# First full version of the fused LoRA-MoE projection and cluster-gated FFN kernel: five hand-synchronised engine programs, split-precision matmuls, staged SBUF and PSUM reuse

A Trainium2 kernel in raw Bass, reviewed for correctness before it was run.

## The reference

~~~python
import numpy as np
import jax
import jax.numpy as jnp
def _softmax(x, axis=-1):
    return jax.nn.softmax(x, axis=axis)
def _gelu(x):
    return jax.nn.gelu(x, approximate=True)
def _silu(x):
    return jax.nn.silu(x)
def _sigmoid(x):
    return jax.nn.sigmoid(x)
def _layernorm(x, axis=-1, eps=1e-05):
    m = jnp.mean(x, axis=axis, keepdims=True)
    v = jnp.var(x, axis=axis, keepdims=True)
    return (x - m) / jnp.sqrt(v + eps)
def _scatter_add(tgt, idx, src, axis=0):
    return tgt.at[idx].add(src)
def _segment_sum(src, seg, n):
    return jax.ops.segment_sum(src, seg, n)
kernel_name = 'mk_adaln_ffn_d1_seqx_r4_1817b6'
def setup_inputs(seed: int=0):
    np.random.seed(seed)
    _w = jnp.asarray
    def _rec_inputs():
        import jax
        import jax.numpy as jnp
        _rk = jax.random.key(seed)
        x = -0.000125 + 0.9999 * jax.random.normal(jax.random.fold_in(_rk, 1), (8, 256, 1024), jnp.float32)
        _lenS = 256 - jax.random.randint(jax.random.fold_in(_rk, 7), (8,), 0, max(1, 256 // 4) + 1, jnp.int32)
        _lenS2 = 256 - jax.random.randint(jax.random.fold_in(_rk, 8), (8,), 0, max(1, 256 // 4) + 1, jnp.int32)
        itok_B_0_7 = jax.random.randint(jax.random.fold_in(_rk, 11), (8,), 0, 8, jnp.int32)
        return (x, itok_B_0_7)
    x, itok_B_0_7 = _rec_inputs()
    def _L0_cond_setup():
        import jax, jax.numpy as jnp
        import numpy as np
        TOP_K = 2
        LANG_BIAS = 5.0
        SCALING = 32.0 / 16.0
        LANGUAGE_PAD_ID = -1
        key = jax.random.key(seed)
        ks = jax.random.split(key, 6)
        B, T, D, O, E, R = (4, 512, 1024, 1024, 8, 16)
        x = jax.random.normal(ks[0], (B, T, D), dtype=jnp.float32)
        language_ids = jax.random.randint(ks[1], (B,), 0, E).astype(jnp.int64)
        W = jax.random.normal(ks[2], (O, D), dtype=jnp.float32) * (1.0 / np.sqrt(D))
        Wr = jax.random.normal(ks[3], (E, D), dtype=jnp.float32) * (1.0 / np.sqrt(D))
        A = jax.random.normal(ks[4], (E, R, D), dtype=jnp.float32) * (1.0 / np.sqrt(D))
        Bm = jax.random.normal(ks[5], (O, R), dtype=jnp.float32) * 0.0
        Bm = jnp.broadcast_to(Bm, (E, O, R)) + jax.random.normal(ks[5], (E, O, R), dtype=jnp.float32) * 0.02
        return {'x': x, 'language_ids': language_ids, 'W': W, 'Wr': Wr, 'A': A, 'B': Bm}
    _L0_cond_all = _L0_cond_setup()
    _L0_cond_in = {k: v for k, v in _L0_cond_all.items() if k in ('W', 'Wr', 'A', 'B')}
    del _L0_cond_all
    def _L0_ffn_setup():
        import jax, jax.numpy as jnp
        import numpy as np
        IN_F = 1024
        OUT_F = 1024
        N_CLUSTERS = 64
        THRESHOLD = 0.01
        TEMPERATURE = 0.1
        BATCH, SEQ = (4, 512)
        key = jax.random.key(seed)
        k1, k2, k3, k4, k5 = jax.random.split(key, 5)
        s = 1.0 / np.sqrt(IN_F)
        return {'input': jax.random.normal(k1, (BATCH, SEQ, IN_F), dtype=jnp.float32), 'weight': jax.random.normal(k2, (OUT_F, IN_F), dtype=jnp.float32) * s, 'bias': jax.random.uniform(k3, (OUT_F,), dtype=jnp.float32, minval=-s, maxval=s), 'centroids': jax.random.normal(k4, (N_CLUSTERS, IN_F), dtype=jnp.float32) * s, 'assignments': jax.random.randint(k5, (OUT_F,), 0, N_CLUSTERS, dtype=jnp.int32)}
    _L0_ffn_all = _L0_ffn_setup()
    _L0_ffn_in = {k: v for k, v in _L0_ffn_all.items() if k in ('weight', 'bias', 'centroids', 'assignments')}
    del _L0_ffn_all
    return {'x': x, 'itok_B_0_7': itok_B_0_7, 'L0_cond_W': _L0_cond_in['W'], 'L0_cond_Wr': _L0_cond_in['Wr'], 'L0_cond_A': _L0_cond_in['A'], 'L0_cond_B': _L0_cond_in['B'], 'L0_ffn_weight': _L0_ffn_in['weight'], 'L0_ffn_bias': _L0_ffn_in['bias'], 'L0_ffn_centroids': _L0_ffn_in['centroids'], 'L0_ffn_assignments': _L0_ffn_in['assignments']}
def reference(x, itok_B_0_7, L0_cond_W, L0_cond_Wr, L0_cond_A, L0_cond_B, L0_ffn_weight, L0_ffn_bias, L0_ffn_centroids, L0_ffn_assignments):
    import jax
    import jax.numpy as jnp
    def _L0_cond_ref(x, language_ids, W, Wr, A, B):
        import jax, jax.numpy as jnp
        import numpy as np
        TOP_K = 2
        LANG_BIAS = 5.0
        SCALING = 32.0 / 16.0
        LANGUAGE_PAD_ID = -1
        base = jnp.einsum('btd,od->bto', x, W)
        E = Wr.shape[0]
        logits = jnp.einsum('btd,ed->bte', x.astype(jnp.float32), Wr.astype(jnp.float32))
        expert_targets = language_ids
        valid = expert_targets >= 0
        tgt = jnp.where(valid, expert_targets, 0)
        bias = jax.nn.one_hot(tgt, E, dtype=logits.dtype) * LANG_BIAS
        bias = jnp.where(valid[:, None], bias, 0.0)
        logits = logits + bias[:, None, :]
        topw, topi = jax.lax.top_k(logits, TOP_K)
        weights = jax.nn.softmax(topw, axis=-1)
        gates = jnp.sum(jax.nn.one_hot(topi, E, dtype=weights.dtype) * weights[..., None], axis=-2)
        gates = gates.astype(x.dtype)
        h = jnp.einsum('btd,erd->bter', x, A)
        lora_out = jnp.einsum('bter,bte,eor->bto', h, gates, B)
        return base + SCALING * lora_out
    def _L0_ffn_ref(input, weight, bias, centroids, assignments):
        import jax, jax.numpy as jnp
        import numpy as np
        IN_F = 1024
        OUT_F = 1024
        N_CLUSTERS = 64
        THRESHOLD = 0.01
        TEMPERATURE = 0.1
        BATCH, SEQ = (4, 512)
        shape = input.shape
        x = input.reshape(-1, shape[-1])
        dots = jax.nn.softmax(x @ centroids.T / TEMPERATURE, axis=-1)
        hits = dots > THRESHOLD
        query_sel = jnp.any(hits, axis=1)
        cluster_sel = jnp.any(hits, axis=0)
        row_sel = cluster_sel[assignments]
        dense = x @ weight.T + bias
        out = jnp.where(query_sel[:, None] & row_sel[None, :], dense, jnp.zeros((), dense.dtype))
        return out.reshape(*shape[:-1], -1)
    x = x + _L0_ffn_ref(_L0_cond_ref(x, itok_B_0_7, L0_cond_W, L0_cond_Wr, L0_cond_A, L0_cond_B), L0_ffn_weight, L0_ffn_bias, L0_ffn_centroids, L0_ffn_assignments)
    return x
_drawn_inputs = setup_inputs
def setup_inputs(seed=0):
    import zlib
    import numpy as np
    out = dict(_drawn_inputs(seed))
    spreads = {}
    factors = {'L0_cond_Wr': 4.992, 'L0_ffn_bias': 4.394}
    for name, (base, spread) in spreads.items():
        noise = np.random.default_rng([zlib.crc32(name.encode()), seed]).standard_normal(out[name].shape)
        drawn = base * np.exp(spread * noise) if base else spread * noise
        out[name] = jnp.asarray(drawn.astype(out[name].dtype))
    for name, factor in factors.items():
        out[name] = (out[name] * factor).astype(out[name].dtype)
    return out
~~~

## The kernel

A first version; none has passed the check yet.

The kernel folds the base projection into the FFN weight (G = WᵀVᵀ) and into the centroids, so each token needs only products with A, Wr, the folded centroids and G. Every operand of these products is split into float32r high and low parts, and each product is taken in three passes to stay close to fp32. Stage 1 builds the folded centroids and transposes V. Stage 2 routes 256 tokens per trip while it builds one block of G, and stage 3 runs the main product with bias, masks and residual. All ordering is by explicit semaphores, and SBUF and PSUM regions are reused between stages.

~~~python
from contextlib import ExitStack
import concourse.bass as bass
from concourse import mybir
ALU = mybir.AluOpType
ACT = mybir.ActivationFunctionType
AX_X = mybir.AxisListType.X
F32 = mybir.dt.float32
F32R = mybir.dt.float32r
BF16 = mybir.dt.bfloat16
I32 = mybir.dt.int32
U32 = mybir.dt.uint32
P = 128
HALF = 512
LANG_BIAS = 5.0
SCALING = 2.0
THRESHOLD = 0.01
TEMPERATURE = 0.1
def adaln_ffn_kernel(nc, x, ids, W, Wr, A, B, V, bias, cent, assign, out):
    NB, S, D = x.shape
    O = W.shape[0]
    E, R, _ = A.shape
    C = cent.shape[0]
    FO = V.shape[0]
    ER = E * R
    T = NB * S
    NT = T // P
    NPAIR = NT // 2
    KD = D // P
    KO = O // P
    NV = FO // P
    AW = ER + E
    AWG = AW + C
    PAIRS_PER_LOOP = 2
    NLOOP = NPAIR // PAIRS_PER_LOOP
    TURN_V = 1
    TURN_PAIR = TURN_V + NV
    TURN_MAIN = TURN_PAIR + NT
    assert S == 2 * P and ER == P and KD == KO == NV == NPAIR == 8 and FO == 2 * HALF and C <= P
    x_t = x.rearrange("b s d -> (b s) d")
    out_t = out.rearrange("b s d -> (b s) d")
    W_t = W.rearrange("(p j) d -> p j d", j=KO)
    B_t = B.rearrange("e (p j) r -> p e (j r)", j=KO)
    def b_view(raw):
        return raw[:].rearrange("p (e a) b -> p e (a b)", e=E)
    def b_raw_view(raw):
        return raw[:].rearrange("p e (j r) -> p j e r", r=R)
    def b_split_view(split):
        return split[:].rearrange("p j (e r) -> p j e r", r=R)
    with ExitStack() as ctx:
        def sb(name, shape, dt, stack=ctx):
            return stack.enter_context(nc.sbuf_tensor(name, shape, dt))
        def sem(name):
            return ctx.enter_context(nc.semaphore(name))
        ident = sb("ident", [P, P], F32)
        aw_hi = sb("aw_hi", [P, KD, AWG], F32R)
        aw_lo = sb("aw_lo", [P, KD, AWG], F32R)
        gb_hi = sb("gb_hi", [P, C], F32R)
        gb_lo = sb("gb_lo", [P, C], F32R)
        xraw = [sb(f"xraw{b}", [P, D], F32) for b in range(2)]
        xt_hi = [sb("xt0_hi", [P, KD, P], F32R), None]
        xt_lo = [sb("xt0_lo", [P, KD, P], F32R), None]
        hgt_all = sb("hgt_all", [P, T], F32)
        onehot_a = sb("onehot_a", [C, FO], BF16)
        iota8 = sb("iota8", [P, E], F32)
        pidx = sb("pidx", [P, 1], F32)
        lang_bias = sb("lang_bias", [P, NB, E], F32)
        ones_b = sb("ones_b", [P, P], BF16)
        hit_sum = sb("hit_sum", [P, 2, C], F32)
        hit_b = sb("hit_b", [P, 2, C], BF16)
        csel = sb("csel", [C, P], BF16)
        qsel = sb("qsel", [P, NT], F32)
        rl = sb("rl", [P, 2, E], F32)
        m8 = sb("m8", [P, 2, 8], F32)
        idx8 = sb("idx8", [P, 2, 8], U32)
        diff = sb("diff", [P, 2], F32)
        e2 = sb("e2", [P, 2], F32)
        den = sb("den", [P, 2], F32)
        wts = sb("wts", [P, 2, 2], F32)
        pick = sb("pick", [P, 2, 2, E], F32)
        gates = sb("gates", [P, 2, E], F32)
        hg = sb("hg", [P, 2, ER], F32)
        mx = sb("mx", [P, 2], F32)
        negb = sb("negb", [P, 2], F32)
        ex = sb("ex", [P, 2, C], F32)
        esum = sb("esum", [P, 2], F32)
        rsum = sb("rsum", [P, 2], F32)
        hits = sb("hits", [P, 2, C], F32)
        with ExitStack() as early:
            a_raw = sb("a_raw", [ER, D], F32, early)
            wr_raw = sb("wr_raw", [E, D], F32, early)
            cent_raw = sb("cent_raw", [C, O], F32, early)
            vraw = [sb(f"vraw{b}", [P, O], F32, early) for b in range(2)]
            ids_raw = sb("ids_raw", [P, NB], I32, early)
            as_raw = sb("as_raw", [C, FO], I32, early)
            as_neg = sb("as_neg", [C, FO], F32, early)
            as_wrap = sb("as_wrap", [C, FO], F32, early)
            as_idx = sb("as_idx", [C, FO], F32, early)
        g_hi = sb("g_hi", [P, KD + 1, FO], F32R)
        g_lo = sb("g_lo", [P, KD + 1, FO], F32R)
        with ExitStack() as middle:
            vt_hi = sb("vt_hi", [P, KO, FO], F32R, middle)
            vt_lo = sb("vt_lo", [P, KO, FO], F32R, middle)
            wraw = [sb(f"wraw{b}", [P, KO, P], F32, middle) for b in range(2)]
            w_hi = [sb(f"w{b}_hi", [P, KO, P], F32R, middle) for b in range(2)]
            w_lo = [sb(f"w{b}_lo", [P, KO, P], F32R, middle) for b in range(2)]
            with ExitStack() as first:
                ct_hi = sb("ct_hi", [P, KO, C], F32R, first)
                ct_lo = sb("ct_lo", [P, KO, C], F32R, first)
            hgt_hi = sb("hgt_hi", [P, 2 * P], F32R, middle)
            hgt_lo = sb("hgt_lo", [P, 2 * P], F32R, middle)
        xt_hi[1] = sb("xt1_hi", [P, KD, P], F32R)
        xt_lo[1] = sb("xt1_lo", [P, KD, P], F32R)
        hx_hi = [sb(f"hx{b}_hi", [P, P], F32R) for b in range(2)]
        hx_lo = [sb(f"hx{b}_lo", [P, P], F32R) for b in range(2)]
        bias_row = sb("bias_row", [P, FO], F32)
        mask_row = sb("mask_row", [P, FO], F32)
        dense = sb("dense", [P, FO], F32)
        masked = [sb(f"masked{b}", [P, FO], F32) for b in range(2)]
        result = [sb(f"result{b}", [P, FO], F32) for b in range(2)]
        ps_turn = ctx.enter_context(nc.psum_tensor("ps_turn", [P, 2, HALF], F32))
        ps_aw = ctx.enter_context(nc.psum_tensor("ps_aw", [P, 2, HALF], F32))
        ps_out = ctx.enter_context(nc.psum_tensor("ps_out", [P, 2, FO], F32))
        ps_g = ps_out[:, 0, :]
        ps_hgt = ps_out[:, 1, 0:2 * P]
        small_landed = sem("small_landed")
        assign_landed = sem("assign_landed")
        bias_landed = sem("bias_landed")
        w_landed = [sem(f"w_landed{b}") for b in range(2)]
        v_landed = [sem(f"v_landed{b}") for b in range(2)]
        x_landed = [sem(f"x_landed{b}") for b in range(2)]
        out_stored = [sem(f"out_stored{b}") for b in range(2)]
        const_ready = sem("const_ready")
        setup_step = sem("setup_step")
        small_turned = sem("small_turned")
        small_hi = sem("small_hi")
        small_lo = sem("small_lo")
        turned = [sem(f"turned{h}") for h in range(2)]
        turn_hi = [sem(f"turn_hi{h}") for h in range(2)]
        turn_lo = [sem(f"turn_lo{h}") for h in range(2)]
        w_hi_done = [sem(f"w_hi_done{b}") for b in range(2)]
        w_lo_done = [sem(f"w_lo_done{b}") for b in range(2)]
        gc_ready = [sem(f"gc_ready{b}") for b in range(2)]
        gc_hi = [sem(f"gc_hi{b}") for b in range(2)]
        gc_lo = [sem(f"gc_lo{b}") for b in range(2)]
        g_ready = [sem(f"g_ready{c}") for c in range(2)]
        g_hi_done = [sem(f"g_hi_done{c}") for c in range(2)]
        g_lo_done = [sem(f"g_lo_done{c}") for c in range(2)]
        aw_ready = [sem(f"aw_ready{c}") for c in range(2)]
        router = sem("router")
        e2_ready = sem("e2_ready")
        gates_ready = sem("gates_ready")
        hg_ready = sem("hg_ready")
        hgt_ready = sem("hgt_ready")
        hgt_stored = sem("hgt_stored")
        hgt_hi_done = sem("hgt_hi_done")
        hgt_lo_done = sem("hgt_lo_done")
        logits_ready = sem("logits_ready")
        soft = sem("soft")
        exp_done = sem("exp_done")
        hit_ready = sem("hit_ready")
        count_ready = sem("count_ready")
        csel_ready = sem("csel_ready")
        mask_ready = sem("mask_ready")
        mask_done = sem("mask_done")
        hx_hi_done = sem("hx_hi_done")
        hx_lo_done = sem("hx_lo_done")
        main_ready = [sem(f"main_ready{b}") for b in range(2)]
        added = [sem(f"added{b}") for b in range(2)]
        masked_done = [sem(f"masked_done{b}") for b in range(2)]
        result_done = [sem(f"result_done{b}") for b in range(2)]
        ROUTER_STEPS = 11
        SOFT_STEPS = 7
        block = ctx.enter_context(nc.Block())
        @block.sync
        def _(sp):
            sp.dma_start(a_raw[:], A.rearrange("e r d -> (e r) d")).then_inc(small_landed, 16)
            sp.dma_start(wr_raw[:], Wr).then_inc(small_landed, 16)
            sp.dma_start(cent_raw[:], cent).then_inc(small_landed, 16)
            def load_w(buf, visit, d):
                sp.wait_ge(w_hi_done[buf], visit)
                sp.wait_ge(w_lo_done[buf], visit)
                sp.dma_start(wraw[buf][:], W_t[:, :, bass.ts(d, P)]).then_inc(w_landed[buf], 16)
            def load_b(buf, visit):
                sp.wait_ge(w_hi_done[buf], visit)
                sp.wait_ge(w_lo_done[buf], visit)
                sp.dma_start(b_view(wraw[buf]), B_t).then_inc(w_landed[buf], 16)
            def load_v(buf, block):
                sp.dma_start(vraw[buf][:], V[bass.ts(block, P), :]).then_inc(v_landed[buf], 16)
            def load_x(buf, tile):
                sp.dma_start(xraw[buf][:], x_t[bass.ts(tile, P), :]).then_inc(x_landed[buf], 16)
            for s in range(2):
                load_w(s, 0, s)
                load_v(s, s)
            sp.dma_start(ids_raw[:], ids.partition_broadcast(P)).then_inc(assign_landed, 16)
            sp.dma_start(as_raw[:], assign.partition_broadcast(C)).then_inc(assign_landed, 16)
            with sp.Fori(1, NLOOP) as i:
                for s in range(2):
                    load_w(s, i, 2 * i + s)
                    sp.wait_ge(turned[1], TURN_V + 2 * i + s - 1)
                    load_v(s, 2 * i + s)
            load_b(0, NLOOP)
            load_w(1, NLOOP, 0)
            load_x(0, 0)
            load_x(1, 1)
            def stage2(i, s, last):
                if last:
                    load_b(1, NLOOP + 4)
                else:
                    load_w(s, NLOOP + 1 + i, 2 * i + s + 1)
                for c in range(2):
                    sp.wait_ge(turned[1], TURN_PAIR + 4 * i + 2 * s + 1 + c)
                    load_x(c, c if last else 4 * i + 2 * s + 2 + c)
            with sp.Fori(0, NLOOP - 1) as i:
                for s in range(2):
                    stage2(i, s, False)
            stage2(NLOOP - 1, 0, False)
            stage2(NLOOP - 1, 1, True)
            sp.wait_ge(g_ready[1], KD + 1)
            sp.dma_start(bias_row[:], bias.partition_broadcast(P)).then_inc(bias_landed, 16)
            def stage3(i, b, last):
                sp.wait_ge(result_done[b], i + 1)
                sp.dma_start(out_t[bass.ts(2 * i + b, P), :], result[b][:]).then_inc(out_stored[b], 16)
                if not last:
                    sp.wait_ge(turned[1], TURN_MAIN + 2 * i + b + 1)
                    load_x(b, 2 * i + 2 + b)
            with sp.Fori(0, NPAIR - 1) as i:
                for b in range(2):
                    stage3(i, b, False)
            for b in range(2):
                stage3(NPAIR - 1, b, True)
            for b in range(2):
                sp.wait_ge(out_stored[b], 16 * NPAIR)
        @block.gpsimd
        def _(pool):
            nc.gpsimd.memset(ident[:], 0.0).then_inc(const_ready, 1)
            pool.wait_ge(const_ready, 1)
            nc.gpsimd.affine_select(out=ident[:], in_=ident[:], compare_op=ALU.not_equal, fill=1.0, base=0,
                                    pattern=[[-1, P]], channel_multiplier=1).then_inc(const_ready, 1)
            nc.gpsimd.iota(iota8[:], [[1, E]], base=0, channel_multiplier=0,
                           allow_small_or_imprecise_dtypes=True).then_inc(const_ready, 1)
            nc.gpsimd.iota(pidx[:], [[0, 1]], base=0, channel_multiplier=1,
                           allow_small_or_imprecise_dtypes=True).then_inc(const_ready, 1)
            nc.gpsimd.memset(ones_b[:], 1.0).then_inc(const_ready, 1)
            with pool.Fori(0, NPAIR) as i:
                for b in range(2):
                    pool.wait_ge(masked_done[b], i + 1)
                    pool.wait_ge(x_landed[b], 16 * (NPAIR + 1 + i))
                    pool.wait_ge(out_stored[b], 16 * i)
                    nc.gpsimd.tensor_tensor(result[b][:], masked[b][:], xraw[b][:],
                                            ALU.add).then_inc(result_done[b], 1)
        @block.scalar
        def _(act):
            def copy(dst, src):
                return nc.scalar.activation(dst, src, ACT.Copy)
            def turn_to(dst_of_half, turn):
                for h in range(2):
                    act.wait_ge(turned[h], turn + 1)
                    copy(dst_of_half(h), ps_turn[:, h, :].rearrange("p (k t) -> p k t", t=P)).then_inc(turn_hi[h], 1)
            def split_w(buf, visit, is_b=False):
                act.wait_ge(w_landed[buf], 16 * (visit + 1))
                if is_b:
                    copy(b_split_view(w_hi[buf]), b_raw_view(wraw[buf])).then_inc(w_hi_done[buf], 1)
                else:
                    copy(w_hi[buf][:], wraw[buf][:]).then_inc(w_hi_done[buf], 1)
            def xt_half(b):
                return lambda h: xt_hi[b][:, 4 * h:4 * h + 4, :]
            turn_to(lambda h: aw_hi[:, 4 * h:4 * h + 4, 0:ER], 0)
            act.wait_ge(small_turned, 2)
            copy(aw_hi[:, :, ER:AW], ps_aw[:, 0, 0:KD * E].rearrange("p (k e) -> p k e", e=E)).then_inc(small_hi, 1)
            copy(ct_hi[:], ps_aw[:, 1, 0:KO * C].rearrange("p (k c) -> p k c", c=C)).then_inc(small_hi, 1)
            def centroid_block(s, visit, dst):
                act.wait_ge(gc_ready[s], visit + 1)
                copy(dst, ps_aw[:, s, 0:C]).then_inc(gc_hi[s], 1)
            with act.Fori(0, NLOOP) as i:
                for s in range(2):
                    act.wait_ge(gc_ready[s], i)
                    split_w(s, i)
                    centroid_block(s, i, aw_hi[:, bass.ds(2 * i + s, 1), AW:AWG].rearrange("p a c -> p (a c)"))
                    turn_to(lambda h: vt_hi[:, 4 * h:4 * h + 4, bass.ts(2 * i + s, P)], TURN_V + 2 * i + s)
            act.wait_ge(gc_ready[0], NLOOP)
            split_w(0, NLOOP, is_b=True)
            centroid_block(0, NLOOP, gb_hi[:])
            act.wait_ge(gc_ready[1], NLOOP)
            split_w(1, NLOOP)
            def g_half(c, m):
                act.wait_ge(g_ready[c], m + 1)
                copy(g_hi[:, bass.ds(m, 1), c * HALF:(c + 1) * HALF].rearrange("p a f -> p (a f)"),
                     ps_g[:, c * HALF:(c + 1) * HALF]).then_inc(g_hi_done[c], 1)
            def stage2(i, s, last):
                n = 2 * i + s
                act.wait_ge(aw_ready[1], n)
                turn_to(xt_half(0), TURN_PAIR + 2 * n)
                act.wait_ge(gc_ready[0], NLOOP + 1)
                act.wait_ge(g_ready[1], n)
                split_w(s, NLOOP + 1 + i, is_b=last)
                act.wait_ge(aw_ready[0], n + 1)
                turn_to(xt_half(0), TURN_PAIR + 2 * n + 1)
                g_half(0, n)
                act.wait_ge(router, ROUTER_STEPS * n + 6)
                nc.scalar.activation(e2[:], diff[:], ACT.Exp).then_inc(e2_ready, 1)
                act.wait_ge(hgt_ready, n + 1)
                copy(hgt_hi[:], ps_hgt).then_inc(hgt_hi_done, 1)
                copy(hgt_all[:, bass.ts(n, 2 * P)], ps_hgt).then_inc(hgt_stored, 1)
                g_half(1, n)
                act.wait_ge(logits_ready, n + 1)
                act.wait_ge(soft, SOFT_STEPS * n + 2)
                for c in range(2):
                    nc.scalar.activation(ex[:, c, :], ps_aw[:, c, AW:AWG], ACT.Exp, bias=negb[:, c:c + 1],
                                         scale=1.0 / TEMPERATURE, accum_out=esum[:, c:c + 1]).then_inc(exp_done, 1)
            with act.Fori(0, NLOOP - 1) as i:
                for s in range(2):
                    stage2(i, s, False)
            stage2(NLOOP - 1, 0, False)
            stage2(NLOOP - 1, 1, True)
            def split_hg(b, tile):
                copy(hx_hi[b][:], hgt_all[:, bass.ts(tile, P)]).then_inc(hx_hi_done, 1)
            act.wait_ge(aw_ready[1], NPAIR)
            turn_to(xt_half(0), TURN_MAIN)
            g_half(0, KD)
            g_half(1, KD)
            act.wait_ge(hgt_stored, NPAIR)
            split_hg(0, 0)
            act.wait_ge(mask_ready, 1)
            copy(mask_row[:].rearrange("p (c f) -> p c f", c=2), ps_aw[:]).then_inc(mask_done, 1)
            with act.Fori(0, NPAIR - 1) as i:
                act.wait_ge(main_ready[1], i)
                turn_to(xt_half(1), TURN_MAIN + 2 * i + 1)
                split_hg(1, 2 * i + 1)
                act.wait_ge(main_ready[0], i + 1)
                turn_to(xt_half(0), TURN_MAIN + 2 * i + 2)
                split_hg(0, 2 * i + 2)
            act.wait_ge(main_ready[1], NPAIR - 1)
            turn_to(xt_half(1), TURN_MAIN + NT - 1)
            split_hg(1, NT - 1)
        @block.vector
        def _(dve):
            def rest(dst, src, hi):
                return nc.vector.tensor_tensor(dst, src, hi.bitcast(F32), ALU.subtract)
            def turn_to(hi_of_half, lo_of_half, turn):
                for h in range(2):
                    dve.wait_ge(turn_hi[h], turn + 1)
                    rest(lo_of_half(h), ps_turn[:, h, :].rearrange("p (k t) -> p k t", t=P),
                         hi_of_half(h)).then_inc(turn_lo[h], 1)
            def split_w(buf, visit, is_b=False):
                dve.wait_ge(w_hi_done[buf], visit + 1)
                if is_b:
                    rest(b_split_view(w_lo[buf]), b_raw_view(wraw[buf]),
                         b_split_view(w_hi[buf])).then_inc(w_lo_done[buf], 1)
                else:
                    rest(w_lo[buf][:], wraw[buf][:], w_hi[buf][:]).then_inc(w_lo_done[buf], 1)
            def turn_x(b, turn):
                turn_to(lambda h: xt_hi[b][:, 4 * h:4 * h + 4, :], lambda h: xt_lo[b][:, 4 * h:4 * h + 4, :], turn)
            turn_to(lambda h: aw_hi[:, 4 * h:4 * h + 4, 0:ER], lambda h: aw_lo[:, 4 * h:4 * h + 4, 0:ER], 0)
            dve.wait_ge(small_hi, 1)
            rest(aw_lo[:, :, ER:AW], ps_aw[:, 0, 0:KD * E].rearrange("p (k e) -> p k e", e=E),
                 aw_hi[:, :, ER:AW]).then_inc(small_lo, 1)
            dve.wait_ge(small_hi, 2)
            rest(ct_lo[:], ps_aw[:, 1, 0:KO * C].rearrange("p (k c) -> p k c", c=C),
                 ct_hi[:]).then_inc(small_lo, 1)
            def centroid_block(s, visit, hi, lo):
                dve.wait_ge(gc_hi[s], visit + 1)
                rest(lo, ps_aw[:, s, 0:C], hi).then_inc(gc_lo[s], 1)
            with dve.Fori(0, NLOOP) as i:
                for s in range(2):
                    split_w(s, i)
                    centroid_block(s, i, aw_hi[:, bass.ds(2 * i + s, 1), AW:AWG].rearrange("p a c -> p (a c)"),
                                   aw_lo[:, bass.ds(2 * i + s, 1), AW:AWG].rearrange("p a c -> p (a c)"))
                    turn_to(lambda h: vt_hi[:, 4 * h:4 * h + 4, bass.ts(2 * i + s, P)],
                            lambda h: vt_lo[:, 4 * h:4 * h + 4, bass.ts(2 * i + s, P)], TURN_V + 2 * i + s)
            split_w(0, NLOOP, is_b=True)
            centroid_block(0, NLOOP, gb_hi[:], gb_lo[:])
            dve.wait_ge(const_ready, 5)
            dve.wait_ge(assign_landed, 32)
            nc.vector.memset(hit_sum[:], 0.0).then_inc(setup_step, 1)
            nc.vector.tensor_tensor(lang_bias[:], ids_raw[:].unsqueeze(2).broadcast_to([P, NB, E]),
                                    iota8[:].unsqueeze(1).broadcast_to([P, NB, E]),
                                    ALU.is_equal).then_inc(setup_step, 1)
            nc.vector.tensor_scalar(as_neg[:], as_raw[:], 0.0, float(C), ALU.is_lt, ALU.mult).then_inc(setup_step, 1)
            dve.wait_ge(setup_step, 3)
            nc.vector.tensor_scalar(lang_bias[:], lang_bias[:], LANG_BIAS, None, ALU.mult).then_inc(setup_step, 1)
            nc.vector.tensor_tensor(as_wrap[:], as_raw[:], as_neg[:], ALU.add).then_inc(setup_step, 1)
            dve.wait_ge(setup_step, 5)
            nc.vector.tensor_scalar(as_idx[:], as_wrap[:], 0.0, float(C - 1), ALU.max, ALU.min).then_inc(setup_step, 1)
            dve.wait_ge(setup_step, 6)
            nc.vector.tensor_scalar(onehot_a[:], as_idx[:], pidx[0:C, :], None, ALU.is_equal).then_inc(setup_step, 1)
            dve.wait_ge(setup_step, 7)
            split_w(1, NLOOP)
            def g_half(c, m):
                dve.wait_ge(g_hi_done[c], m + 1)
                at = (slice(None), bass.ds(m, 1), slice(c * HALF, (c + 1) * HALF))
                rest(g_lo[at].rearrange("p a f -> p (a f)"), ps_g[:, c * HALF:(c + 1) * HALF],
                     g_hi[at].rearrange("p a f -> p (a f)")).then_inc(g_lo_done[c], 1)
            def route(n):
                base = ROUTER_STEPS * n
                dve.wait_ge(aw_ready[1], n + 1)
                nc.vector.tensor_tensor(rl[:], ps_aw[:, :, ER:AW],
                                        lang_bias[:, bass.ds(n, 1), :].broadcast_to([P, 2, E]),
                                        ALU.add).then_inc(router, 1)
                dve.wait_ge(router, base + 1)
                for c in range(2):
                    nc.vector.max(m8[:, c, :], rl[:, c, :]).then_inc(router, 1)
                dve.wait_ge(router, base + 3)
                for c in range(2):
                    nc.vector.max_index(idx8[:, c, :], m8[:, c, :], rl[:, c, :]).then_inc(router, 1)
                nc.vector.tensor_tensor(diff[:], m8[:, :, 1], m8[:, :, 0], ALU.subtract).then_inc(router, 1)
                dve.wait_ge(router, base + 5)
                nc.vector.tensor_tensor(pick[:], iota8[:].unsqueeze(1).unsqueeze(1).broadcast_to([P, 2, 2, E]),
                                        idx8[:, :, 0:2].unsqueeze(3).broadcast_to([P, 2, 2, E]),
                                        ALU.is_equal).then_inc(router, 1)
                dve.wait_ge(e2_ready, n + 1)
                nc.vector.tensor_scalar(den[:], e2[:], 1.0, 1.0 / SCALING, ALU.add, ALU.mult).then_inc(router, 1)
                dve.wait_ge(router, base + 8)
                nc.vector.reciprocal(wts[:, :, 0], den[:]).then_inc(router, 1)
                dve.wait_ge(router, base + 9)
                nc.vector.tensor_tensor(wts[:, :, 1], wts[:, :, 0], e2[:], ALU.mult).then_inc(router, 1)
                dve.wait_ge(router, base + 10)
                nc.vector.tensor_tensor(pick[:], pick[:], wts[:].unsqueeze(3).broadcast_to([P, 2, 2, E]),
                                        ALU.mult).then_inc(router, 1)
                dve.wait_ge(router, base + 11)
                nc.vector.tensor_tensor(gates[:], pick[:, :, 0, :], pick[:, :, 1, :],
                                        ALU.add).then_inc(gates_ready, 1)
                dve.wait_ge(gates_ready, n + 1)
                nc.vector.tensor_tensor(hg[:].rearrange("p c (e r) -> p c e r", r=R),
                                        ps_aw[:, :, 0:ER].rearrange("p c (e r) -> p c e r", r=R),
                                        gates[:].unsqueeze(3).broadcast_to([P, 2, E, R]),
                                        ALU.mult).then_inc(hg_ready, 1)
            def softmax_hits(n):
                base = SOFT_STEPS * n
                dve.wait_ge(logits_ready, n + 1)
                nc.vector.tensor_reduce(mx[:], ps_aw[:, :, AW:AWG], AX_X, ALU.max).then_inc(soft, 1)
                dve.wait_ge(soft, base + 1)
                nc.vector.tensor_scalar(negb[:], mx[:], -1.0 / TEMPERATURE, None, ALU.mult).then_inc(soft, 1)
                dve.wait_ge(exp_done, 2 * n + 2)
                nc.vector.reciprocal(rsum[:], esum[:]).then_inc(soft, 1)
                dve.wait_ge(soft, base + 3)
                for c in range(2):
                    nc.vector.tensor_scalar(hits[:, c, :], ex[:, c, :], rsum[:, c:c + 1], THRESHOLD,
                                            ALU.mult, ALU.is_gt).then_inc(soft, 1)
                dve.wait_ge(soft, base + 5)
                nc.vector.tensor_reduce(qsel[:, bass.ts(n, 2)], hits[:], AX_X, ALU.max).then_inc(soft, 1)
                nc.vector.tensor_tensor(hit_sum[:], hit_sum[:], hits[:], ALU.add).then_inc(soft, 1)
            def stage2(i, s, last):
                n = 2 * i + s
                turn_x(0, TURN_PAIR + 2 * n)
                split_w(s, NLOOP + 1 + i, is_b=last)
                turn_x(0, TURN_PAIR + 2 * n + 1)
                g_half(0, n)
                route(n)
                dve.wait_ge(hgt_hi_done, n + 1)
                rest(hgt_lo[:], ps_hgt, hgt_hi[:]).then_inc(hgt_lo_done, 1)
                g_half(1, n)
                softmax_hits(n)
            with dve.Fori(0, NLOOP - 1) as i:
                for s in range(2):
                    stage2(i, s, False)
            stage2(NLOOP - 1, 0, False)
            stage2(NLOOP - 1, 1, True)
            dve.wait_ge(soft, SOFT_STEPS * NPAIR)
            nc.vector.tensor_copy(hit_b[:], hit_sum[:]).then_inc(hit_ready, 1)
            def split_hg(b, tile):
                dve.wait_ge(hx_hi_done, tile + 1)
                rest(hx_lo[b][:], hgt_all[:, bass.ts(tile, P)], hx_hi[b][:]).then_inc(hx_lo_done, 1)
            def finish(b, i):
                tile = 2 * i + b
                dve.wait_ge(main_ready[b], i + 1)
                nc.vector.tensor_tensor(dense[:], ps_out[:, b, :], bias_row[:], ALU.add).then_inc(added[b], 1)
                dve.wait_ge(added[b], i + 1)
                dve.wait_ge(result_done[b], i)
                nc.vector.scalar_tensor_tensor(out=masked[b][:], in0=dense[:], scalar=qsel[:, bass.ds(tile, 1)],
                                               in1=mask_row[:], op0=ALU.mult, op1=ALU.mult).then_inc(masked_done[b], 1)
            turn_x(0, TURN_MAIN)
            g_half(0, KD)
            dve.wait_ge(count_ready, 1)
            nc.vector.tensor_scalar(csel[:], ps_aw[0:C, 0, 0:P], 0.0, None, ALU.is_gt).then_inc(csel_ready, 1)
            g_half(1, KD)
            split_hg(0, 0)
            dve.wait_ge(mask_done, 1)
            dve.wait_ge(bias_landed, 16)
            with dve.Fori(0, NPAIR - 1) as i:
                turn_x(1, TURN_MAIN + 2 * i + 1)
                split_hg(1, 2 * i + 1)
                finish(0, i)
                turn_x(0, TURN_MAIN + 2 * i + 2)
                split_hg(0, 2 * i + 2)
                finish(1, i)
            turn_x(1, TURN_MAIN + NT - 1)
            split_hg(1, NT - 1)
            for b in range(2):
                finish(b, NPAIR - 1)
        @block.tensor
        def _(pe):
            def turn(src_of_k, number):
                for h in range(2):
                    if not (isinstance(number, int) and number == 0):
                        pe.wait_ge(turn_lo[h], number)
                    for k in range(4):
                        last = nc.tensor.transpose(ps_turn[:, h, k * P:(k + 1) * P], src_of_k(4 * h + k), ident[:])
                    last.then_inc(turned[h], 1)
            def product(dst, left, right, j0=0, j1=KO, of=KO):
                for j in range(j0, j1):
                    l_hi, l_lo = left(j)
                    r_hi, r_lo = right(j)
                    nc.tensor.matmul(dst, l_hi, r_hi, start=(j == 0), stop=False)
                    nc.tensor.matmul(dst, l_hi, r_lo, start=False, stop=False)
                    last = nc.tensor.matmul(dst, l_lo, r_hi, start=False, stop=(j == of - 1))
                return last
            pe.wait_ge(const_ready, 2)
            pe.wait_ge(small_landed, 48)
            turn(lambda k: a_raw[:, k * P:(k + 1) * P], 0)
            for k in range(KD):
                last = nc.tensor.transpose(ps_aw[:, 0, k * E:(k + 1) * E], wr_raw[:, k * P:(k + 1) * P],
                                           ident[0:E, 0:E])
            last.then_inc(small_turned, 1)
            for j in range(KO):
                last = nc.tensor.transpose(ps_aw[:, 1, j * C:(j + 1) * C], cent_raw[:, j::KO], ident[0:C, 0:C])
            last.then_inc(small_turned, 1)
            def w_block(buf):
                return lambda j: (w_hi[buf][:, j, :], w_lo[buf][:, j, :])
            def centroid_block(buf, visit):
                pe.wait_ge(w_lo_done[buf], visit + 1)
                pe.wait_ge(gc_lo[buf], visit)
                last = product(ps_aw[:, buf, 0:C], w_block(buf), lambda j: (ct_hi[:, j, :], ct_lo[:, j, :]))
                last.then_inc(gc_ready[buf], 1)
            pe.wait_ge(small_lo, 2)
            with pe.Fori(0, NLOOP) as i:
                for s in range(2):
                    centroid_block(s, i)
                    pe.wait_ge(v_landed[s], 16 * (i + 1))
                    turn(lambda k: vraw[s][:, k::KO], TURN_V + 2 * i + s)
            centroid_block(0, NLOOP)
            def g_part(buf, c, j0, j1):
                return product(ps_g[:, c * HALF:(c + 1) * HALF], w_block(buf),
                               lambda j: (vt_hi[:, j, c * HALF:(c + 1) * HALF], vt_lo[:, j, c * HALF:(c + 1) * HALF]),
                               j0, j1)
            def token_product(c, number):
                for h in range(2):
                    pe.wait_ge(turn_lo[h], number + 1)
                last = product(ps_aw[:, c, 0:AWG], lambda k: (xt_hi[0][:, k, :], xt_lo[0][:, k, :]),
                               lambda k: (aw_hi[:, k, :], aw_lo[:, k, :]))
                last.then_inc(aw_ready[c], 1)
            def turn_tile(b, visit, number):
                pe.wait_ge(x_landed[b], 16 * (visit + 1))
                turn(lambda k: xraw[b][:, k * P:(k + 1) * P], number)
            for h in range(2):
                pe.wait_ge(turn_lo[h], TURN_PAIR)
                pe.wait_ge(gc_lo[h], NLOOP + 1 - h)
            def stage2(i, s):
                n = 2 * i + s
                buf = 1 - s
                turn_tile(0, n, TURN_PAIR + 2 * n)
                pe.wait_ge(w_lo_done[buf], NLOOP + 1 + i if buf else NLOOP + 2 + i)
                pe.wait_ge(g_lo_done[0], n)
                g_part(buf, 0, 0, 6)
                pe.wait_ge(exp_done, 2 * n)
                token_product(0, TURN_PAIR + 2 * n)
                turn_tile(1, n, TURN_PAIR + 2 * n + 1)
                g_part(buf, 0, 6, KO).then_inc(g_ready[0], 1)
                pe.wait_ge(g_lo_done[1], n)
                g_part(buf, 1, 0, 2)
                token_product(1, TURN_PAIR + 2 * n + 1)
                g_part(buf, 1, 2, 7)
                pe.wait_ge(hg_ready, n + 1)
                pe.wait_ge(hgt_lo_done, n)
                pe.wait_ge(hgt_stored, n)
                for c in range(2):
                    last = nc.tensor.transpose(ps_hgt[:, c * P:(c + 1) * P], hg[:, c, :], ident[:])
                last.then_inc(hgt_ready, 1)
                g_part(buf, 1, 7, KO).then_inc(g_ready[1], 1)
                pe.wait_ge(hgt_lo_done, n + 1)
                for c in range(2):
                    for hl, gb in ((hgt_hi, gb_hi), (hgt_hi, gb_lo), (hgt_lo, gb_hi)):
                        last = nc.tensor.matmul(ps_aw[:, c, AW:AWG], hl[:, c * P:(c + 1) * P], gb[:],
                                                start=False, stop=True, skip_group_check=True)
                last.then_inc(logits_ready, 1)
            with pe.Fori(0, NLOOP) as i:
                for s in range(2):
                    stage2(i, s)
            turn_tile(0, NPAIR, TURN_MAIN)
            pe.wait_ge(w_lo_done[1], NLOOP + 5)
            pe.wait_ge(g_lo_done[0], KD)
            g_part(1, 0, 0, KO).then_inc(g_ready[0], 1)
            pe.wait_ge(hit_ready, 1)
            pe.wait_ge(exp_done, NT)
            for c in range(2):
                last = nc.tensor.matmul(ps_aw[0:C, 0, 0:P], hit_b[:, c, :], ones_b[:], start=(c == 0), stop=(c == 1))
            last.then_inc(count_ready, 1)
            pe.wait_ge(g_lo_done[1], KD)
            g_part(1, 1, 0, KO).then_inc(g_ready[1], 1)
            pe.wait_ge(csel_ready, 1)
            for c in range(2):
                last = nc.tensor.matmul(ps_aw[:, c, :], csel[:], onehot_a[:, c * HALF:(c + 1) * HALF],
                                        start=True, stop=True)
            last.then_inc(mask_ready, 1)
            def main_tile(b, i, tile, turn_next):
                for h in range(2):
                    pe.wait_ge(turn_lo[h], TURN_MAIN + tile + 1)
                pe.wait_ge(hx_lo_done, tile + 1)
                pe.wait_ge(added[b], i)
                for k in range(KD + 1):
                    l_hi = xt_hi[b][:, k, :] if k < KD else hx_hi[b][:]
                    l_lo = xt_lo[b][:, k, :] if k < KD else hx_lo[b][:]
                    first, final = k == 0, k == KD
                    for g in (g_hi, g_lo):
                        for c in range(2):
                            nc.tensor.matmul(ps_out[:, b, c * HALF:(c + 1) * HALF], l_hi,
                                             g[:, k, c * HALF:(c + 1) * HALF], start=first and g is g_hi, stop=False)
                    for c in range(2):
                        last = nc.tensor.matmul(ps_out[:, b, c * HALF:(c + 1) * HALF], l_lo,
                                                g_hi[:, k, c * HALF:(c + 1) * HALF], start=False, stop=final)
                    if k == 5 and turn_next:
                        turn_tile(1 - b, NPAIR + i + b, TURN_MAIN + tile + 1)
                last.then_inc(main_ready[b], 1)
            for c in range(2):
                pe.wait_ge(g_lo_done[c], KD + 1)
            pe.wait_ge(hgt_stored, NPAIR)
            with pe.Fori(0, NPAIR - 1) as i:
                for b in range(2):
                    main_tile(b, i, 2 * i + b, True)
            main_tile(0, NPAIR - 1, NT - 2, True)
            main_tile(1, NPAIR - 1, NT - 1, False)
_INS = ["x", "itok_B_0_7", "L0_cond_W", "L0_cond_Wr", "L0_cond_A", "L0_cond_B",
        "L0_ffn_weight", "L0_ffn_bias", "L0_ffn_centroids", "L0_ffn_assignments"]
def kernel(**inputs):
    import numpy as np
    import concourse.bacc as bacc
    from concourse.bass_utils import run_bass_kernel_spmd
    nc = bacc.Bacc("TRN2", target_bir_lowering=False, num_devices=1)
    arrays, args = {}, []
    for name in _INS:
        a = np.ascontiguousarray(inputs[name])
        arrays[f"in_{name}"] = a
        args.append(nc.dram_tensor(f"in_{name}", a.shape, mybir.dt.from_np(a.dtype), kind="ExternalInput").ap())
    shape = inputs["x"].shape
    out = nc.dram_tensor("out_0", shape, F32, kind="ExternalOutput").ap()
    adaln_ffn_kernel(nc, *args, out)
    r = run_bass_kernel_spmd(nc, [arrays], core_ids=[0])
    return r.results[0]["out_0"]
~~~

## The check

The check is the build for the chip, then a run in the instruction-level simulator with its race detector on. The run must end, and the outputs must be finite and agree with the reference within bounds. The ways it can end:

A. it passes
B. a data race: two accesses to the same memory (SBUF, PSUM or DRAM) that nothing orders, a PSUM bank conflict among them
C. a semaphore race: a wait that different increments can meet, or an increment or clear that is not ordered with a wait and can change what the wait sees
D. deadlock or hang: instructions wait on each other for ever, whether the build finds the cycle, the simulator stops, or the run times out
E. NaN or inf turns up in an output or on the way
F. wrong values: finite, but they differ from the reference by more than the check allows
G. a read of memory that was never written or still holds another tile's data, or an access out of bounds
H. the build refuses the kernel: no space, an operand or instruction that the hardware rules do not allow, or a check of the builder such as low-precision accumulation
I. the chip stops the program with an error

## The review, before the run

**PSUM, in order of risk.**

`ps_hgt` is half of one bank (`ps_out[:, 1, 0:2 * P]`). PE transposes `hg` into it, and ACT then reads it twice: `copy(hgt_hi[:], ps_hgt).then_inc(hgt_hi_done, 1)` and `copy(hgt_all[:, bass.ts(n, 2 * P)], ps_hgt).then_inc(hgt_stored, 1)`. DVE waits only for the first (`dve.wait_ge(hgt_hi_done, n + 1)`) and then runs `rest(hgt_lo[:], ps_hgt, hgt_hi[:])`.

The increment that releases DVE also ends the instruction in front of ACT's second copy. Both engines therefore read 256 columns of the same bank on all 128 partitions with nothing between them, in all eight trips. The Trainium skill's PSUM page counts a ScalarE read against a VectorE read in one bank and quadrant as a collision. PE does wait for both `hgt_lo_done` and `hgt_stored`, so no write is involved. The outcome depends on whether the detector counts two reads. A DVE wait on `hgt_stored` would close it.

The other PSUM places are closed:
- `ps_turn`: PE waits `turn_lo[h] >= number`, ACT waits `turned[h]`, DVE waits `turn_hi[h]`; the halves are separate banks.
- `ps_aw`: a new pair waits `exp_done >= 2n`, and `hg_ready` was waited for earlier. The logit matmuls with `start=False` add onto columns that the token product set, and no later start touches those banks first.
- `ps_g`: `g_lo_done[c] >= n` guards each half.
- `ps_out` in the main stage: `added[b] >= i`, plus `g_lo_done >= 9` and `hgt_stored >= 8` on entry.

**Counts.** Turns are 1 + 8 + 16 = 25 = `TURN_MAIN`. `router` rises 11 per pair and `diff` is the sixth step, as ACT expects; `soft` rises 7. Each W buffer has nine visits, so the last B block's wait for `NLOOP + 5` = 9 is right. `x_landed` is 144 per buffer when the main stage starts, matching `16 * (NPAIR + 1 + i)`. No DMA semaphore lets a later load satisfy an earlier wait.

**Deadlock.** In the main stage PE turns tile 2i+2 only after SP reloads `xraw[0]`. That needs `result_done[0]`, which needs `finish(0, i)`. DVE reaches it before the next turn, so there is no cycle. Stage 2 also walks through.

**SBUF reuse.**
- `g_hi` covers the early buffers, and the last 32 bytes of `as_idx` fall in `g_lo`. DVE passes `setup_step` 7 before releasing W block 0, so those reads are finished.
- `hgt_hi` lies over `ct_hi`, which PE finished earlier.
- The stage 3 rows lie over `vt`; their first writers follow `g_ready[1] >= 9`.
- `dense` is written again in the final `finish(1, 7)` with no wait on the preceding masked read. This is write-after-read on in-order DVE; earlier trips are ordered through pool, SP, PE and ACT. It is a small risk.

**Space.** With 32-byte padding the persistent tensors take 44,800 bytes, G 73,728, the V/W area 90,112 and the centroids 4,096. That totals 212,736 against about 212,992 usable. Builder constants or coarser padding could tip it over.

**Layouts and dtypes.** The `(p j)` split of the output dimension agrees across W, V, B and the centroids. Pair n is batch n, so the `lang_bias` index is right. All matmul operands are float32r written by ACT or DVE, or bf16. No instruction reads two PSUM tensors. The merge `"p a f -> p (a f)"` over a one-long dimension relies on the builder accepting it.

**Numerics.** The three-pass split is near fp32. The largest of 64 softmax terms is at least 1/64 > 0.01, so the query mask is robust. Router ties are very unlikely, and the scaling of 2 is folded into `den`. Every `aw` column is written before use.

**Least trusted:** the unordered ACT and DVE reads of `ps_hgt`.

Chances: A 33%, B 46%, C 2%, D 3%, E 1%, F 4%, G 1%, H 9%, I 1%.

Forecast: B.

## The result

The version failed with a data race.

~~~text
PsumBankConflict: PSUM bank conflict (core 0): DVE READ(ps_out) and the earlier Activation READ(ps_out) both use PSUM bank 6, partitions 0-31, and nothing orders them: the earlier instruction is Activation instruction #48 and engine DVE is only synchronized with Activation instructions through #47. Two engines may not access one 2048-byte PSUM bank within the same 32-partition quadrant at the same time, reads included and whether or not their bytes overlap (here partitions 0-127 on Activation and 0-127 on DVE): the bank is one single-ported RAM per partition and the hardware does not arbitrate. On trn2 the NEFF runs to completion and NRT reports TRAINIUM_NC_ERROR_TYPE_PSUM_COLLISION (NRT_EXEC_COMPLETED_WITH_ERR, code 1004), a colliding read can return corrupted data and a colliding Activation or DVE write is mostly dropped; measured for every pairing of a PE write, an Activation read or write and a DVE read or write in one block, clean across quadrants and across banks. Order the two with a semaphore wait, or put them on different banks. (neuron-cc's scheduler fences such pairs, in a pass concourse does not run; Tile serializes the accesses to each PSUM bank.)
Prior Instruction I-446 : ACT Activation out=[dt.float32@hgt_all_set:R[Activation_tmp_444][[2048, 128], [1, 256]]] in=[dt.float32@ps_out_set+1024:[[2048, 128], [1, 256]], 0, 1, 0] func=ActivationFunctionType.Copy  update:S[hgt_stored]++1
Current Instruction I-839 : DVE TensorTensor wait:S[hgt_hi_done]>=R[DVE_tmp_781] out=[dt.float32r@hgt_lo_set:[[256, 128], [1, 256]]] in=[dt.float32@ps_out_set+1024:[[2048, 128], [1, 256]], dt.float32@hgt_hi_set:[[256, 128], [1, 256]]] op=AluOpType.subtract  update:S[hgt_lo_done]++1
~~~

## The repair

A later version passed the same check. Against the failing version:

~~~diff
--- before.py
+++ after.py
@@ -168,7 +168,7 @@
         added = [sem(f"added{b}") for b in range(2)]
         masked_done = [sem(f"masked_done{b}") for b in range(2)]
         result_done = [sem(f"result_done{b}") for b in range(2)]
-        ROUTER_STEPS = 11
+        ROUTER_STEPS = 13
         SOFT_STEPS = 7
         block = ctx.enter_context(nc.Block())
         @block.sync
@@ -296,11 +296,10 @@
                 act.wait_ge(aw_ready[0], n + 1)
                 turn_to(xt_half(0), TURN_PAIR + 2 * n + 1)
                 g_half(0, n)
-                act.wait_ge(router, ROUTER_STEPS * n + 6)
+                act.wait_ge(router, ROUTER_STEPS * n + 7)
                 nc.scalar.activation(e2[:], diff[:], ACT.Exp).then_inc(e2_ready, 1)
                 act.wait_ge(hgt_ready, n + 1)
                 copy(hgt_hi[:], ps_hgt).then_inc(hgt_hi_done, 1)
-                copy(hgt_all[:, bass.ts(n, 2 * P)], ps_hgt).then_inc(hgt_stored, 1)
                 g_half(1, n)
                 act.wait_ge(logits_ready, n + 1)
                 act.wait_ge(soft, SOFT_STEPS * n + 2)
@@ -393,30 +392,38 @@
             def route(n):
                 base = ROUTER_STEPS * n
                 dve.wait_ge(aw_ready[1], n + 1)
-                nc.vector.tensor_tensor(rl[:], ps_aw[:, :, ER:AW],
-                                        lang_bias[:, bass.ds(n, 1), :].broadcast_to([P, 2, E]),
-                                        ALU.add).then_inc(router, 1)
+                def biased(c):
+                    nc.vector.tensor_tensor(rl[:, c, :], ps_aw[:, c, ER:AW],
+                                            lang_bias[:, bass.ds(n, 1), :].rearrange("p a e -> p (a e)"),
+                                            ALU.add).then_inc(router, 1)
+                def gap(c):
+                    nc.vector.tensor_tensor(diff[:, c:c + 1], m8[:, c, 1:2], m8[:, c, 0:1],
+                                            ALU.subtract).then_inc(router, 1)
+                biased(0)
                 dve.wait_ge(router, base + 1)
-                for c in range(2):
-                    nc.vector.max(m8[:, c, :], rl[:, c, :]).then_inc(router, 1)
+                biased(1)
+                nc.vector.max(m8[:, 0, :], rl[:, 0, :]).then_inc(router, 1)
                 dve.wait_ge(router, base + 3)
-                for c in range(2):
-                    nc.vector.max_index(idx8[:, c, :], m8[:, c, :], rl[:, c, :]).then_inc(router, 1)
-                nc.vector.tensor_tensor(diff[:], m8[:, :, 1], m8[:, :, 0], ALU.subtract).then_inc(router, 1)
+                gap(0)
+                nc.vector.max(m8[:, 1, :], rl[:, 1, :]).then_inc(router, 1)
+                nc.vector.max_index(idx8[:, 0, :], m8[:, 0, :], rl[:, 0, :]).then_inc(router, 1)
                 dve.wait_ge(router, base + 5)
+                gap(1)
+                nc.vector.max_index(idx8[:, 1, :], m8[:, 1, :], rl[:, 1, :]).then_inc(router, 1)
+                dve.wait_ge(router, base + 8)
                 nc.vector.tensor_tensor(pick[:], iota8[:].unsqueeze(1).unsqueeze(1).broadcast_to([P, 2, 2, E]),
                                         idx8[:, :, 0:2].unsqueeze(3).broadcast_to([P, 2, 2, E]),
                                         ALU.is_equal).then_inc(router, 1)
                 dve.wait_ge(e2_ready, n + 1)
                 nc.vector.tensor_scalar(den[:], e2[:], 1.0, 1.0 / SCALING, ALU.add, ALU.mult).then_inc(router, 1)
-                dve.wait_ge(router, base + 8)
+                dve.wait_ge(router, base + 10)
                 nc.vector.reciprocal(wts[:, :, 0], den[:]).then_inc(router, 1)
-                dve.wait_ge(router, base + 9)
+                dve.wait_ge(router, base + 11)
                 nc.vector.tensor_tensor(wts[:, :, 1], wts[:, :, 0], e2[:], ALU.mult).then_inc(router, 1)
-                dve.wait_ge(router, base + 10)
+                dve.wait_ge(router, base + 12)
                 nc.vector.tensor_tensor(pick[:], pick[:], wts[:].unsqueeze(3).broadcast_to([P, 2, 2, E]),
                                         ALU.mult).then_inc(router, 1)
-                dve.wait_ge(router, base + 11)
+                dve.wait_ge(router, base + 13)
                 nc.vector.tensor_tensor(gates[:], pick[:, :, 0, :], pick[:, :, 1, :],
                                         ALU.add).then_inc(gates_ready, 1)
                 dve.wait_ge(gates_ready, n + 1)
@@ -448,6 +455,7 @@
                 route(n)
                 dve.wait_ge(hgt_hi_done, n + 1)
                 rest(hgt_lo[:], ps_hgt, hgt_hi[:]).then_inc(hgt_lo_done, 1)
+                nc.vector.tensor_copy(hgt_all[:, bass.ts(n, 2 * P)], ps_hgt).then_inc(hgt_stored, 1)
                 g_half(1, n)
                 softmax_hits(n)
             with dve.Fori(0, NLOOP - 1) as i:
@@ -462,6 +470,7 @@
                 rest(hx_lo[b][:], hgt_all[:, bass.ts(tile, P)], hx_hi[b][:]).then_inc(hx_lo_done, 1)
             def finish(b, i):
                 tile = 2 * i + b
+                dve.wait_ge(masked_done[1 - b], i + b)
                 dve.wait_ge(main_ready[b], i + 1)
                 nc.vector.tensor_tensor(dense[:], ps_out[:, b, :], bias_row[:], ALU.add).then_inc(added[b], 1)
                 dve.wait_ge(added[b], i + 1)
~~~

## Which parts matter

Each of these was run through the same check:

- only the part of the repair at lines 303 to 303 (from `copy(hgt_all[:, bass.ts(n, 2 * P)], ps_hgt).then_inc(hgt_stored, 1)`) of the failing version: deadlocked ("DeadlockException: Deadlock detected! / simulate(): machine quiescent with 29 timeline(s) still parked — deadlock: /   core 0 I-1619: parked on DeviceAcquire { device: Engine { engine: PE, component: WAIT_STAGE }, role: OTHER, parts: DeviceParts { mask: 65535, mode: 0 } }")
- only the part of the repair at lines 396 to 407 (from `nc.vector.tensor_tensor(rl[:], ps_aw[:, :, ER:AW],`) of the failing version: failed with a data race ("RaceCondition: Single-core race (core 0) / READ(diff) without proper synchronization with prior op WRITE(diff) which is DVE instruction #59, but this READ is only synchronized with DVE instructions through #58. / Prior Instruction I-817 : DVE TensorTensor wait:S[router]>=R[DVE_tmp_814] out=[dt.float32@diff_set+1:[[2, 128], [1, 1]]] in=[dt.float32@m8_set+9:[[16, 128], [1, 1]], dt.float32@m8_set+8:[[16, 128], [1, 1]]] op=AluOpType.subtract  update:S[router]++1")
- only the part of the repair at lines 412 to 419 (from `dve.wait_ge(router, base + 8)`) of the failing version: deadlocked ("DeadlockException: Deadlock detected! / simulate(): machine quiescent with 7 timeline(s) still parked — deadlock: /   core 0 I-1482: parked on SemWait { wait: SyncWait { sync_type: semaphore, id: 143, ant_name: Some("hg_ready"), wait_mode: sem_ge_reg, wait_value: None, wait_reg: Some("PE_tmp_1343") }, receive_overhead_ns: 12 }")
- the repair without its part at lines 171 to 171 (from `ROUTER_STEPS = 11`) of the failing version: failed with a data race ("RaceCondition: Single-core race (core 0) / READ(rl) without proper synchronization with prior op WRITE(rl) which is DVE instruction #84, but this READ is only synchronized with DVE instructions through #82. / Prior Instruction I-901 : DVE TensorTensor out=[dt.float32@rl_set:[[16, 128], [1, 8]]] in=[dt.float32@ps_aw_set+128:[[1024, 128], [1, 8]], dt.float32@lang_bias_set:R[DVE_tmp_906][[64, 128], [1, 8]]] op=AluOpType.add  update:S[router]++1")
- the repair without its part at lines 299 to 299 (from `act.wait_ge(router, ROUTER_STEPS * n + 6)`) of the failing version: failed with a data race ("RaceCondition: Single-core race (core 0) / READ(diff) without proper synchronization with prior op WRITE(diff) which is DVE instruction #59, but this READ is only synchronized with DVE instructions through #58. / Prior Instruction I-801 : DVE TensorTensor wait:S[router]>=R[DVE_tmp_798] out=[dt.float32@diff_set+1:[[2, 128], [1, 1]]] in=[dt.float32@m8_set+9:[[16, 128], [1, 1]], dt.float32@m8_set+8:[[16, 128], [1, 1]]] op=AluOpType.subtract  update:S[router]++1")
- the repair without its part at lines 396 to 407 (from `nc.vector.tensor_tensor(rl[:], ps_aw[:, :, ER:AW],`) of the failing version: deadlocked ("DeadlockException: Deadlock detected! / simulate(): machine quiescent with 7 timeline(s) still parked — deadlock: /   core 0 I-1486: parked on SemWait { wait: SyncWait { sync_type: semaphore, id: 143, ant_name: Some("hg_ready"), wait_mode: sem_ge_reg, wait_value: None, wait_reg: Some("PE_tmp_1347") }, receive_overhead_ns: 12 }")

## Why

**The fault.** In `stage2`, ACT reads `ps_hgt` twice in a row:

`copy(hgt_hi[:], ps_hgt).then_inc(hgt_hi_done, 1)`
`copy(hgt_all[:, bass.ts(n, 2 * P)], ps_hgt).then_inc(hgt_stored, 1)`

DVE waits only for the first read, with `dve.wait_ge(hgt_hi_done, n + 1)`, and then runs `rest(hgt_lo[:], ps_hgt, hgt_hi[:])`. The increment that releases DVE comes one instruction before ACT's second read. Nothing orders that second read against DVE's.

**The numbers fit.** `ps_turn` and `ps_aw` take two banks each, so `ps_out` starts at bank 4. `ps_hgt` begins 1024 fp32 elements into it, which is bank 6.

ACT issues 4 activations before its first loop, 32 in the loop and 3 after it. In the first pair it issues two turns, one W split, two turns, one G half and the exponential, which makes 46. The `hgt_hi` copy is #47 and the `hgt_all` copy is #48. The message says DVE is "only synchronized with Activation instructions through #47", so the first pair already fails.

**What removes it.** The repair deletes ACT's copy and adds `nc.vector.tensor_copy(hgt_all[:, bass.ts(n, 2 * P)], ps_hgt).then_inc(hgt_stored, 1)` after DVE's subtraction. ACT's only remaining read of bank 6 is the one DVE waits for. PE still waits on `hgt_stored` and `hgt_lo_done` before it writes there again. This is a real cure: no second ACT read is left.

The two lines belong together. With only the deletion, the run deadlocked. By the code, PE in the second pair reaches `pe.wait_ge(hgt_stored, n)`, which stands before the transposes of that pair. The sole increment stood earlier, in ACT's first pair, and is gone, so no engine can release PE. The message names only an item parked on PE's wait stage, so this link is read from the code.

**What has nothing to do with it.** `ROUTER_STEPS`, ACT's router wait and both parts of `route` form one separate reordering that computes `diff` per tile. They stand or fall together:
- In the new order `gap(1)` is router step 7. With ACT still waiting for 6, the run raced on `diff`: DVE #59, synchronized through #58.
- With the old head and the new tail, `router` reaches at most 8 while DVE waits for `base + 10`. The increments that would meet that wait stand later in DVE's own program. `hg` is never written, and PE parks on `hg_ready`.
- With 13 steps but the constant left at 11, `router` already holds 13 when the second pair waits for 12, so `rl` is read unordered.

That last run also bears on the fault. Its failing write is DVE #84, the second pair's first `biased(0)` by count. The run therefore passed the first pair's `ps_hgt` reads without the conflict, with both `hgt` lines in place and the rest of the repair except line 171.

**Not settled.** The two `hgt` lines alone were not run. Nor was the smaller change of keeping ACT's copy and adding a DVE wait on `hgt_stored`; the code shows no cycle from it.

The new `dve.wait_ge(masked_done[1 - b], i + b)` orders a rewrite of `dense` after the previous read of it. Only the last `finish(1, NPAIR - 1)` plainly lacked that order. Whether the check would have objected there is not run.

## On a chip

Yes, it would probably do harm. The Trainium skill's PSUM page reports a ScalarE read against a VectorE read in one bank and quadrant as a measured collision, with status 1004 and mostly wrong data for the readers, so `hgt_all` or `hgt_lo` could come back corrupted. This kernel was not run on a chip, and the harm depends on the two reads overlapping in time; the code lets them start nearly together.

## The review in hindsight

The review was right, and for the right reason. The deciding step was to put each semaphore beside the instruction that carries it: "The increment that releases DVE also ends the instruction in front of ACT's second copy." From that it named the bank's two readers and the missing order, which is what the tool printed.

One hedge was wider than needed. "The outcome depends on whether the detector counts two reads" left 33% on a pass, although the page it cited already lists reads against reads as a measured collision on the chip. What stayed open about this place was whether the simulator models it.

Its router count (11 steps, `diff` the sixth) agrees with the code of the failing version. It also pointed at the last rewrite of `dense`, which the repair now guards, though no run shows that place failing. The worry about SBUF space did not come true: the version that passed declares the same buffers.

## What to carry to other kernels

When one engine reads one PSUM bank and quadrant more than once and a second engine reads it too, check that each of those reads is ordered against the second engine's, for instance by letting the second wait for the last of those reads, or by moving the extra read to the second engine, behind its wait for the first engine. The Trainium skill's PSUM page counts two reads of one bank and quadrant as a collision, so "both only read" is no excuse. When a read moves to another engine, move its semaphore increment with it: the deletion alone deadlocked here. When steps counted by one semaphore are added or reordered, recount the per-trip constant and every waiter's number together; each partial change that was run raced or hung.
